# Integer-quantised cross-attention followed by routed experts on one NeuronCore

A Trainium2 kernel in raw Bass, and a series of changes to it. Each change is traced through the code, then its result is given.

The kernel projects tokens and context with split FP16 operands, quantises queries, keys and values, and runs cross-attention over eight query tiles of sixteen heads before a routed expert layer. In attention PE forms scores in PSUM, DVE scales them into `staged` and takes the row minimum, and ACT's Exp writes integer probabilities into four rotating `p_int` buffers. SP transposes these by DMA, every fourth head as packed byte pairs that Pool unpacks, and PE multiplies the results in `p_T` with the values. Pool also copies the next queries into `q_now` and normalises the previous tile's rows. Dependencies between engines are ordered by hand-placed semaphores, such as `exp_done`, `probsT_in`, `pv_done` and `q_now_ready`, whose counts grow with the tile and the head.

## The inputs

The reference program's inputs, by name, type and shape:

~~~text
x: float32 [2, 512, 512]
ctx_2048: float32 [2, 1024, 512]
L0_xattn_Wq: float32 [512, 512]
L0_xattn_bq: float32 [512]
L0_xattn_Wkv: float32 [512, 1024]
L0_xattn_bkv: float32 [1024]
L0_xattn_Wp: float32 [512, 512]
L0_xattn_bp: float32 [512]
L0_ffn_Wg: float32 [8, 512, 512]
L0_ffn_Wu: float32 [8, 512, 512]
L0_ffn_Wd: float32 [8, 512, 512]
L0_ffn_Wr: float32 [512, 8]
L0_ffn_temperature: float32 [1]
~~~

## The kernel

This version passes the check below. Parts that the changes do not touch are left out, as marked.

~~~python
import concourse.bass as bass
from concourse import mybir
from contextlib import ExitStack
import numpy as np
F32, F16, BF16 = mybir.dt.float32, mybir.dt.float16, mybir.dt.bfloat16
U8, I16, I32 = mybir.dt.uint8, mybir.dt.int16, mybir.dt.int32
ALU = mybir.AluOpType
ACT = mybir.ActivationFunctionType
AX = mybir.AxisListType
P = 128
T, S, D = 1024, 2048, 512
H, HD = 16, 32
HQ = 8
E, F = 8, 512
HALF = T // 2
DK = D // P
QT, KT = T // P, S // P
SG = S // 512
WS = 64.0
PS = 2.0 ** 14
SUBNORMAL = 2.0 ** 24
Q_BANKS = (4, 5, 7, 3)
LN255 = float(np.log(255.0))
HALVES = (slice(0, 2), slice(2, 4))
PASSES = ((0, 0), (0, 1), (1, 0))
LN_EPS = 1e-5
RSQRT_GUESS = 0x5F3759DF
GOLDEN_CENTER = float(1.0 / np.e)
GOLDEN_LOWER = float(0.5 - np.log(4.0 / 3.0))
GOLDEN_UPPER = 0.5
class Steps:
    def __init__(self, engine, sem, base=0, passed=None):
        self.engine, self.sem, self.base, self.n, self.passed = engine, sem, base, 0, passed
    def mark(self, instruction):
        self.n += 1
        instruction.then_inc(self.sem, 1)
        return self.n
    def after(self, n):
        self.engine.wait_ge(self.sem, self.base + n)
    def link(self, instruction):
        self.mark(instruction)
        self.engine.wait_ge(self.sem, self.base + self.n)
        if self.passed:
            self.passed()
def before(k, n):
    return max(k - n, 0) if isinstance(k, int) else k - n
def xattn_moe(nc, A_x, A_ctx, A_wq, A_bq, A_wkv, A_bkv, A_wp, A_bp, A_wg, A_wu, A_wd, A_wr, A_temp, out):
# ... lines 48 to 51 left out
    x1_rows = nc.dram_tensor("x1_rows", (T, 2 * D), F16, kind="Internal").ap()
    w_rows = [w.rearrange("e (c p) n -> e p c n", p=P) for w in (A_wg, A_wu, A_wd)]
    ctx = ExitStack()
    with ctx:
        def sb(name, shape, dt=F32):
            return ctx.enter_context(nc.sbuf_tensor(name, shape, dt))
        def sem(name):
            return ctx.enter_context(nc.semaphore(name))
# ... lines 60 to 65 left out
        values_region = sb("values_region", [P, KT * D // 2])
        def view(region, at, words, dt, pattern=None, **dims):
            v = region[:, at:at + words]
            if dt != F32:
                v = v.bitcast(dt)
            return v.rearrange(pattern, **dims) if pattern else v
# ... lines 72 to 87 left out
        k_deq = [view(values_region, 1024 + 512 * n, 512, F32, "p (h d) -> p h d", h=H) for n in range(2)]
        k_int = [view(values_region, 2048 + 256 * n, 256, I16, "p (h d) -> p h d", h=H) for n in range(2)]
        x_norm = view(values_region, 2560, 512, F32)
        x_hl = view(values_region, 3072, 512, F16, "p (l d) -> p l d", l=2)
        bp_all = view(values_region, 3584, 512, F32)
        q_cut = [view(work, 12288 + 512 * n, 512, F16, "p (h r d) -> p h r d", h=H, r=2) for n in range(2)]
        q_i16 = [view(work, 13312 + 256 * n, 256, I16, "p (h d) -> p h d", h=H) for n in range(2)]
        v_i16 = view(work, 0, DK * S // 2, I16, "p (m k) -> p m k", m=DK)
        v_T_int = view(work, 4096, DK * S // 2, F16, "p (m k) -> p m k", m=DK)
        p_int = [view(work, 1024 * n, 1024, I16) for n in range(3)] + [view(work, 3072, 512, U8, "p (k c) -> p c k", c=2)]
        p_bits = [view(work, 1024 * n, 1024, F16) for n in range(3)] + [view(work, 3072, 512, I16)]
        pair_T = view(work, 3584, 512, I16, "p (t q) -> p t q", t=KT // 2)
        pair_bytes = view(work, 3584, 512, U8, "p (t q c) -> p c t q", t=KT // 2, c=2)
        staged = [view(spare, 6144 + 2048 * n, 2048, F32) for n in range(2)]
        p_T = [view(work, 4096 + 1024 * n, 1024, F16, "p (t q) -> p t q", t=KT) for n in range(4)]
        p_T_int = view(work, 4096 + 3072, 1024, I16, "p (c t q) -> p c t q", t=KT // 2, c=2)
        att = view(work, 8192, 512, F32)
        att_hl = view(work, 8704, 512, F16, "p (l d) -> p l d", l=2)
        att_T = view(work, 9216, 512, F16, "p (k t) -> p k t", k=2 * DK)
        q_now = view(work, 9728, 512, F16, "p (h q) -> p h q", h=H // 2)
        wp_hl = view(work, 10240, 2048, F16, "p (l c n) -> p l c n", l=2, c=DK)
        x1 = view(work, 12288, 512, F32)
        x1_norm = view(work, 12800, 512, F32)
        x1_hl = view(work, 13312, 512, F16, "p (l d) -> p l d", l=2)
        g_gt, g_eq = (view(work, 10240 + 512 * n, 512, F32, "p (t a b) -> p t a b", t=QT, a=E) for n in range(2))
        tok_w = view(work, 11264, QT * E * 5 // 2, BF16, "p (t e c) -> p t e c", t=QT, e=E)
        slot = view(work, 11424, QT * E, F32, "p (t e) -> p t e", t=QT)
        masks = view(work, 11488, (QT + 1) * E // 2, BF16)
        mask = masks[:, 0:QT * E].rearrange("p (t e) -> p t e", t=QT)
# ... lines 117 to 122 left out
        x_sel = [view(work, 4096 + 2048 * c, 2048, F16, "p (s n) -> p s n", s=DK) for c in range(2)]
        select = view(work, 8192, 2048, BF16, "p (t s) -> p t s", t=QT)
        e_work = resid[:, :, :].rearrange("p t d -> p (t d)")
        tanh_g = [view(e_work, 512 * n, 512, F32) for n in range(2)]
        gate_1 = [view(e_work, 1024 + 512 * n, 512, F32) for n in range(2)]
        hidden = [view(e_work, 2048 + 512 * n, 512, F32) for n in range(2)]
        scratch = sb("scratch", [P, P])
        bias_hl = sb("bias_hl", [P, 2, D], F16)
        bias_one = sb("bias_one", [P, P], F16)
        bv_col = sb("bv_col", [P, DK])
        wr_raw = sb("wr_raw", [P, DK, E])
        wr_hl = sb("wr_hl", [P, 2, DK, E], F16)
        temp = sb("temp", [P, 1])
        r_temp = sb("r_temp", [P, 1])
        k_amax, k_step, k_rstep = (sb(n, [P, H]) for n in ("k_amax", "k_step", "k_rstep"))
        v_part = sb("v_part", [P, DK, SG])
        v_amax, v_step, v_rstep, v_fold = (sb(n, [P, DK]) for n in ("v_amax", "v_step", "v_rstep", "v_fold"))
        ln_stats = sb("ln_stats", [P, QT, 6])
        ln_mv = sb("ln_mv", [P, QT, 2])
# ... lines 142 to 170 left out
        psum = ctx.enter_context(nc.psum_tensor("psum", [P, 8, 512], F32))
        def bank(b):
            return psum[:, b, :]
# ... lines 174 to 186 left out
        v_out = [sem(f"v_out{b}") for b in range(2)]
        ln_summed, ln_ready, x_norm_ready, x_hi, x_cut, xT_in, x_biased = (
            sem(n) for n in ("ln_summed", "ln_ready", "x_norm_ready", "x_hi", "x_cut", "xT_in", "x_biased"))
        wq_hi, wq_ready, wp_hi, wp_ready = (
            sem(n) for n in ("wq_hi", "wq_ready", "wp_hi", "wp_ready"))
        q_full = sem("q_full")
        q_out, q_cut_ready, qT_in = ([sem(f"{n}{b}") for b in range(2)] for n in ("q_out", "q_cut_ready", "qT_in"))
        scores_full, scores_taken, bias_made, exp_done = (
            sem(n) for n in ("scores_full", "scores_taken", "bias_made", "exp_done"))
        pv_done, unpacked = sem("pv_done"), sem("unpacked")
        probsT_in = [sem(f"probsT_in{b}") for b in range(4)]
        att_ready, att_cut, attT_in = (sem(n) for n in ("att_ready", "att_cut", "attT_in"))
        proj_full, proj_out, x1_added, x1T_in = (sem(n) for n in ("proj_full", "proj_out", "x1_added", "x1T_in"))
        att_hi, x1_normed, x1_hi, x1_cut = sem("att_hi"), sem("x1_normed"), sem("x1_hi"), sem("x1_cut")
        q_now_ready, x1_stats, pool_passed = (sem(n) for n in ("q_now_ready", "x1_stats", "pool_passed"))
        deviation_ready = sem("deviation_ready")
        logits_full = sem("logits_full")
        neg_exp, dist_ready, dist_exp = sem("neg_exp"), sem("dist_ready"), sem("dist_exp")
        tri_ready = sem("tri_ready")
        mask_ready, count_full, n_ready = sem("mask_ready"), sem("count_full"), sem("n_ready")
        w_in = [sem(f"w_in{m}") for m in range(3)]
        w_hi = [sem(f"w_hi{m}") for m in range(3)]
        w_ready = [sem(f"w_ready{m}") for m in range(3)]
        select_ready, list_full, slots_ready = sem("select_ready"), sem("list_full"), sem("slots_ready")
# ... lines 211 to 221 left out
        def _(sp):
            def passed():
                sp.sem_inc(sp_passed, 1)
            def load_ctx(g):
                sp.dma_start(ctx_raw, ctx_g[bass.ds(g, 1)].rearrange("a p s d -> (a p) s d")).then_inc(ctx_in, 16)
            load_ctx(0)
            with nc.allow_non_contiguous_dma("small constants"):
                for row in (0, 32):
                    sp.dma_start(bias_raw[row:row + 1, 0, :], A_bkv[0:D].unsqueeze(0)).then_inc(bias_in, 16)
                    sp.dma_start(bias_raw[row:row + 1, 1, :], A_bq.unsqueeze(0)).then_inc(bias_in, 16)
                sp.dma_start(wkv_raw[:, :, 0:D], wkv_v[:, :, 0:D]).then_inc(wkv_in[0], 16)
                sp.dma_start(bv_col[:, :], A_bkv[D:2 * D].rearrange("(m p) -> p m", p=P)).then_inc(small_in, 16)
                sp.dma_start(wkv_raw[:, :, D:2 * D], wkv_v[:, :, D:2 * D]).then_inc(wkv_in[1], 16)
            def transpose_ctx(g):
                for t in range(DK):
                    if t in (0, DK // 2):
                        sp.wait_ge(ctx_cut, 2 * g + t // 2 + 1)
                        passed()
                    sp.dma_start_transpose(ctx_T[:, bass.ds(g, 1), t].rearrange("p a k t -> p (a k) t"),
                                           ctx_hl[:, t].rearrange("p l d -> p (l d)")).then_inc(ctxT_in[t], 16)
            def transpose_keys(i, b):
                sp.wait_ge(k_cut_ready[b], i + 1)
                passed()
                sp.dma_start_transpose(key_parts[:, :, bass.ds(i * 2 * P + b * P, P)], k_cut[b].rearrange("p h r d -> p (h r d)")
                                       ).then_inc(kT_in[b], 16)
            def transpose_x(j):
                sp.wait_ge(x_cut, j + 1)
                passed()
                sp.dma_start_transpose(tok_T[:, :, bass.ds(j * P, P)], x_hl.rearrange("p l d -> p (l d)")).then_inc(xT_in, 16)
            def key_pair(i):
                transpose_keys(i, 0)
                transpose_keys(i, 1)
                transpose_x(i)
# ... lines 255 to 275 left out
            for b in range(2):
                sp.wait_ge(kT_in[b], 16 * KT // 2)
            sp.wait_ge(xT_in, 16 * QT)
            sp.wait_ge(x_biased, QT)
# ... lines 280 to 290 left out
            def load_weights(k, e, matrices=range(3)):
                for m in matrices:
                    sp.wait_ge(w_ready[m], k)
                    passed()
                    src = w_rows[m][bass.ds(e, 1)].rearrange("a p c n -> (a p) c n")
                    sp.dma_start(w_raw[m], src).then_inc(w_in[m], 16)
            def transpose_attention(j):
                sp.wait_ge(att_cut, j + 1)
                passed()
                sp.dma_start_transpose(att_T, att_hl.rearrange("p l d -> p (l d)")).then_inc(attT_in, 16)
            def store_rows(j):
                sp.wait_ge(x1_cut, j + 1)
                passed()
                rows = x1_hl.rearrange("p l d -> p (l d)")
                sp.dma_start_transpose(tok_T[:, :, bass.ds(j * P, P)], rows).then_inc(x1T_in, 16)
                sp.dma_start(x1_rows[bass.ds(j * P, P), :], rows).then_inc(rows_stored, 16)
                sp.dma_start(out_rows[bass.ds(j * P, P), :], x1).then_inc(stored, 16)
            def transpose_tile(i, first, after_rows):
                for h in range(H):
                    u = H * i + h
                    sp.wait_ge(exp_done, u + 1)
                    passed()
                    if not first or h >= 4:
                        if h % 4 == 3:
                            sp.wait_ge(unpacked, 4 * i + h // 4)
                        else:
                            sp.wait_ge(pv_done, u - 3)
                        passed()
                    sp.dma_start_transpose(pair_T if h % 4 == 3 else p_T[h % 4], p_bits[h % 4]).then_inc(probsT_in[h % 4], 16)
                    if first and h in (9, 11, 13):
                        sp.wait_ge(v_rounded, DK)
                        load_weights(0, 0, [(h - 9) // 2])
                    if h == 2 and after_rows:
                        store_rows(i - 2)
                    if h == 3 and not first:
                        transpose_attention(i - 1)
            transpose_tile(0, True, False)
            transpose_tile(1, False, False)
# ... lines 329 to 333 left out
            def transpose_selected(i, par):
                for t in range(DK):
                    sp.wait_ge(gathered[par][t], 16 * i + 16)
                    if t == 0:
                        sp.wait_ge(up_full, DK * before(2 * i + par, 1))
                    passed()
                    sp.dma_start_transpose(x_sel_T[par][:, t], x_sel[par][:, t, :]).then_inc(selT_in[par], 16)
# ... lines 341 to 359 left out
        def _(pool):
            def passed():
                pool.sem_inc(pool_passed, 1)
            own = Steps(pool, pool_step)
# ... lines 364 to 383 left out
            def rsqrt_steps(own, var, y, t):
                own.link(nc.gpsimd.tensor_scalar(var, var, LN_EPS, None, ALU.add))
                own.link(nc.gpsimd.tensor_scalar(y.bitcast(I32), var.bitcast(I32), -0.5, float(RSQRT_GUESS), ALU.mult, ALU.add))
                for _ in range(3):
# ... lines 388 to 390 left out
                    own.link(nc.gpsimd.tensor_tensor(y, y, t, ALU.mult))
            def row(j):
                return resid[:, bass.ds(j, 1), :].rearrange("p a d -> p (a d)")
            def keys_low(j):
                for b in range(2):
                    pool.wait_ge(k_hi, 2 * j + b + 1)
                    nc.gpsimd.tensor_tensor(k_cut[b][:, :, 1, :], k_deq[b], k_cut[b][:, :, 0, :], ALU.subtract
                                            ).then_inc(k_cut_ready[b], 1)
            def x_low(j):
                pool.wait_ge(x_hi, j + 1)
                nc.gpsimd.tensor_tensor(x_hl[:, 1, :], x_norm, x_hl[:, 0, :], ALU.subtract).then_inc(x_cut, 1)
                nc.gpsimd.tensor_tensor(row(j), row(j), bp_all, ALU.add).then_inc(x_biased, 1)
            keys_low(0)
            pool.wait_ge(ln_summed, 1)
            own.mark(nc.gpsimd.tensor_copy(ln_mean[:, :], ln_mv[:, :, 0]))
            own.link(nc.gpsimd.tensor_copy(ln_a[:, :], ln_mv[:, :, 1]))
            rsqrt_steps(own, ln_a[:, :], ln_rstd[:, :], ln_b[:, :])
            pool.sem_inc(ln_ready, 1)
            pool.wait_ge(small_in, 64)
            x_low(0)
            with pool.Fori(1, QT) as j:
                keys_low(j)
                x_low(j)
            def queries_now(i, second):
                pairs = slice(DK * second, DK * second + DK)
                nc.gpsimd.tensor_copy(q_now[:, pairs, :], q_int[:, pairs, bass.ds(i * P, P)]).then_inc(q_now_ready, 1)
            norm_steps = 15
            def attention_lo(j):
                pool.wait_ge(att_hi, j + 1)
                nc.gpsimd.tensor_tensor(att_hl[:, 1, :], att, att_hl[:, 0, :], ALU.subtract).then_inc(att_cut, 1)
            def unpack(i, h, first=False):
                pool.wait_ge(probsT_in[3], 64 * i + 16 * (h // 4 + 1))
                passed()
                if not first:
                    pool.wait_ge(pv_done, H * i + h - 3)
                    passed()
                nc.gpsimd.tensor_copy(p_T_int, pair_bytes).then_inc(unpacked, 1)
            def add_rows(j, half):
                columns = slice(256 * half, 256 * half + 256)
                pool.wait_ge(proj_out, 2 * j + half + 1)
                passed()
                nc.gpsimd.tensor_tensor(x1[:, columns], x1[:, columns], row(j)[:, columns], ALU.add).then_inc(x1_added, 1)
            def deviation(j):
                pool.wait_ge(x1_stats, j + 1)
                passed()
                own = Steps(pool, pool_step, norm_base + norm_steps * j, passed)
                own.link(nc.gpsimd.tensor_copy(ln1_var[:, :], ln1_mv[:, 1:2]))
                rsqrt_steps(own, ln1_var[:, :], ln1_y[:, :], ln1_t[:, :])
                assert own.n == norm_steps
            def normalise(j):
                deviation(j)
                nc.gpsimd.tensor_scalar(x1_norm, x1, ln1_mv[:, 0:1], ln1_y[:, :], ALU.subtract, ALU.mult).then_inc(x1_normed, 1)
                pool.wait_ge(x1_hi, j + 1)
                nc.gpsimd.tensor_tensor(x1_hl[:, 1, :], x1_norm, x1_hl[:, 0, :], ALU.subtract).then_inc(x1_cut, 1)
            def next_queries(i, second):
                pool.wait_ge(scores_full, 2 * H * (i - 1) + H * (1 + second))
                passed()
                queries_now(i, second)
            pool.wait_ge(wq_ready, 1)
            pool.wait_ge(qT_in[0], 16)
            queries_now(0, 0)
            queries_now(0, 1)
            own.base, own.n = own.base + own.n, 0
            pool.wait_ge(wp_hi, DK)
            for c in range(DK):
                own.link(nc.gpsimd.tensor_scalar(wp_raw[:, c, :], wp_raw[:, c, :], v_fold[:, c:c + 1], None, ALU.mult))
                nc.gpsimd.tensor_tensor(wp_hl[:, 1, c, :], wp_raw[:, c, :], wp_hl[:, 0, c, :], ALU.subtract).then_inc(wp_ready, 1)
            for b in range(2):
                pool.wait_ge(qT_in[b], 16 * QT // 2)
            unpack(0, 3, True)
            next_queries(1, 0)
            unpack(0, 7)
            unpack(0, 11)
            norm_base = own.base + own.n
            with pool.Fori(0, QT - 2) as j:
                next_queries(j + 1, 1)
                unpack(j, 15)
                attention_lo(j)
                unpack(j + 1, 3)
                next_queries(j + 2, 0)
                add_rows(j, 0)
                unpack(j + 1, 7)
                add_rows(j, 1)
                unpack(j + 1, 11)
                normalise(j)
            next_queries(QT - 1, 1)
            unpack(QT - 2, 15)
            attention_lo(QT - 2)
            unpack(QT - 1, 3)
            add_rows(QT - 2, 0)
            unpack(QT - 1, 7)
            add_rows(QT - 2, 1)
            unpack(QT - 1, 11)
            deviation(QT - 2)
            pool.sem_inc(deviation_ready, 1)
            unpack(QT - 1, 15)
            def gather(i, par):
                k = 2 * i + par
                pool.wait_ge(slots_ready, k + 1)
                pool.wait_ge(selT_in[par], 64 * i)
                passed()
                for t in range(DK):
                    nc.gpsimd.indirect_dma_start(
                        x_sel[par][:, t, :], None, x1_rows, bass.IndirectOffsetOnAxis(ap=slot_tok[par][:, t:t + 1], axis=0)
                    ).then_inc(gathered[par][t], 16)
            def scatter(i, par):
                k = 2 * i + par
                for t in range(DK):
# ... lines 499 to 503 left out
                    nc.gpsimd.indirect_dma_start(
                        out_rows, bass.IndirectOffsetOnAxis(ap=slot_tok[par][:, t:t + 1], axis=0), y_out[:, t, :], None,
                        compute_op=ALU.add).then_inc(y_added[t], 16)
            def experts(k0):
                i0 = k0 // 2
# ... lines 509 to 527 left out
        def _(act):
# ... lines 529 to 535 left out
            def wkv_high(n):
                act.wait_ge(wkv_in[n], 16)
                part = slice(n * D, (n + 1) * D)
                for half in HALVES:
                    nc.scalar.activation(wkv_hl[:, 0, half, part], wkv_raw[:, half, part], ACT.Copy, scale=WS).then_inc(wkv_hi, 1)
            ctx_high(0)
            act.wait_ge(const_ready, 3)
            act.wait_ge(bias_in, 64)
            nc.scalar.activation(bias_hl[0:1, :, :], bias_raw[0:1, :, :], ACT.Copy, scale=WS).then_inc(bias_cut, 1)
            wkv_high(0)
            nc.scalar.activation(bias_hi[32:33, :, :], bias_raw[32:33, :, :], ACT.Copy, scale=WS).then_inc(bias_cut, 1)
            wkv_high(1)
            act.wait_ge(small_in, 64)
            def key_group(g, following):
                for t in range(DK):
# ... lines 551 to 555 left out
                    nc.scalar.activation(v_T[:, t, bass.ds(g * 512, 512)], bank(2 + b), ACT.Identity,
                                         bias=bv_col[:, t:t + 1], scale=1.0 / WS).then_inc(v_out[b], 1)
                    if b:
                        j = 2 * g + t // 2
# ... lines 560 to 566 left out
            act.wait_ge(wq_in, 16)
            nc.scalar.activation(wq_hl[:, 0], wq_raw, ACT.Copy, scale=WS).then_inc(wq_hi, 1)
            key_group(SG - 1, False)
            act.wait_ge(v_scaled, 2)
            act.wait_ge(wp_in, 16)
            with act.Fori(0, QT // 2) as i:
                nc.scalar.activation(v_i16[:, bass.ds(i, 1), :].rearrange("p a k -> p (a k)"),
                                     v_T[:, bass.ds(i, 1), :].rearrange("p a k -> p (a k)"), ACT.Copy,
                                     scale=v_rstep[:, bass.ds(i, 1)]).then_inc(v_rounded, 1)
                nc.scalar.activation(wp_hl[:, 0, bass.ds(i, 1), :].rearrange("p a n -> p (a n)"),
                                     wp_raw[:, bass.ds(i, 1), :].rearrange("p a n -> p (a n)"), ACT.Copy,
                                     scale=v_fold[:, bass.ds(i, 1)]).then_inc(wp_hi, 1)
                for b in range(2):
                    act.wait_ge(q_out[b], i + 1)
# ... lines 581 to 583 left out
            def cut_weights(k, par, m):
                act.wait_ge(w_in[m], 16 * k + 16)
                nc.scalar.activation(w_hl[par][m][:, 0], w_raw[m], ACT.Copy, scale=WS).then_inc(w_hi[m], 1)
            def cut_attention(j):
                act.wait_ge(att_ready, 2 * j + 2)
                nc.scalar.activation(att_hl[:, 0, :], att, ACT.Copy).then_inc(att_hi, 1)
            def cut_rows(j):
                act.wait_ge(x1_normed, j + 1)
                act.wait_ge(x1T_in, 16 * j)
                act.wait_ge(rows_stored, 16 * j)
                nc.scalar.activation(x1_hl[:, 0, :], x1_norm, ACT.Copy).then_inc(x1_hi, 1)
            def take_projection(j, half):
                if half == 0:
                    act.wait_ge(stored, 16 * j)
                act.wait_ge(proj_full, 2 * j + half + 1)
                nc.scalar.activation(x1[:, 256 * half:256 * half + 256], bank(7)[:, 256:512], ACT.Copy, scale=1.0 / PS).then_inc(proj_out, 1)
            def attention_tile(i, first, after_rows):
                for h in range(H):
                    u = H * i + h
                    act.wait_ge(bias_made, u + 1)
                    if not first or h >= 4:
                        act.wait_ge(probsT_in[h % 4], 64 * i + 16 * (h // 4))
                    scores = staged[h % 2].rearrange("p (c k) -> p c k", c=2) if h % 4 == 3 else staged[h % 2]
                    nc.scalar.activation(p_int[h % 4], scores, ACT.Exp, bias=exp_bias[:, h % 2:h % 2 + 1], scale=-1.0,
                                         accum_out=p_sum[:, h:h + 1]).then_inc(exp_done, 1)
                    if h == 1 and after_rows:
                        cut_rows(i - 2)
                    if h == 3 and not first:
                        cut_attention(i - 1)
                    if h in (8, 12) and not first:
                        take_projection(i - 1, h // 12)
            attention_tile(0, True, False)
            attention_tile(1, False, False)
# ... lines 617 to 622 left out
            cut_weights(0, 0, 1)
            act.wait_ge(wp_ready, DK)
            cut_weights(0, 0, 2)
            cut_rows(QT - 1)
            act.wait_ge(logits_full, 1)
            nc.scalar.activation(g_inh[:, :, :], bank(2)[:, 0:QT * E].rearrange("p (t e) -> p t e", t=QT), ACT.Exp,
                                 scale=r_temp[:, 0:1]).then_inc(neg_exp, 1)
            act.wait_ge(dist_ready, 1)
            nc.scalar.activation(g_fb[:, :, :], g_dist[:, :, :], ACT.Exp, scale=-1.0 / 0.3).then_inc(dist_exp, 1)
            nc.scalar.activation(g_w[:, :, :], g_dist[:, :, :], ACT.Exp, scale=-1.0 / 0.1).then_inc(dist_exp, 1)
            def expert(i, par, following):
                k = 2 * i + par
                def hidden_hi(f):
                    act.wait_ge(hidden_ready[f % 2], 2 * k + f // 2 + 1)
                    nc.scalar.activation(hid_T[par][:, 0, f, :], hidden[f % 2], ACT.Copy).then_inc(hid_hi, 1)
                for f in range(DK):
# ... lines 639 to 641 left out
                    act.wait_ge(hidden_ready[f % 2], 2 * k + f // 2)
                    nc.scalar.activation(tanh_g[f % 2], bank(f % 2), ACT.Tanh, scale=0.5 / WS).then_inc(tanh_ready, 1)
                    if following and f in (1, 2):
                        cut_weights(k + 1, 1 - par, f - 1)
# ... lines 646 to 669 left out
        def _(dve):
            own = Steps(dve, dve_step)
            def heads(v):
                return v.rearrange("p (h d) -> p h d", h=H)
            def each(v):
                return v.unsqueeze(2).to_broadcast([P, H, HD])
            def ctx_low(g):
                for n, half in enumerate(HALVES):
                    dve.wait_ge(ctx_hi, 2 * g + n + 1)
                    dve.sem_inc(dve_passed, 1)
                    nc.vector.tensor_tensor(ctx_hl[:, half, 1, :], ctx_raw[:, half, :], ctx_hl[:, half, 0, :], ALU.subtract
                                            ).then_inc(ctx_cut, 1)
            def wkv_low(n):
                part = slice(n * D, (n + 1) * D)
                for m, half in enumerate(HALVES):
                    dve.wait_ge(wkv_hi, 2 * n + m + 1)
                    nc.vector.scalar_tensor_tensor(wkv_hl[:, 1, half, part], wkv_raw[:, half, part], WS, wkv_hl[:, 0, half, part],
                                                   ALU.mult, ALU.subtract).then_inc(wkv_ready, 1)
# ... lines 688 to 712 left out
            def x_statistics(n, own):
                dve.wait_ge(x_in[n], 16)
                for t in range(n * QT // 2, (n + 1) * QT // 2):
                    own.mark(nc.vector.bn_stats(ln_stats[:, t, :], resid[:, t, :]))
                if n == 1:
                    dve.wait_ge(dve_step, own.base + own.n)
                    for t in range(QT):
                        ins = nc.vector.bn_aggr(ln_mv[:, t, :], ln_stats[:, t, :])
                    ins.then_inc(ln_summed, 1)
            def key_group(g, base, following, first=False):
                own = Steps(dve, dve_step, base)
                for t in range(DK):
# ... lines 725 to 761 left out
            def query_pair(i, i2):
                own = Steps(dve, dve_step, head + 2 * query_steps * i)
                for b in range(2):
                    q_bank = bank(Q_BANKS[2 * i2 + b])
                    quantum = q_quantum[:, bass.ds(2 * i + b, 1), :].rearrange("p a h -> p (a h)")
                    dve.wait_ge(q_full, 2 * i + b + 1)
                    own.link(nc.vector.tensor_reduce(q_amax[:, :], heads(q_bank), AX.X, ALU.max, apply_absolute_value=True))
                    own.link(nc.vector.tensor_scalar(quantum, q_amax[:, :], q_scale / WS / 127.0, 1e-8, ALU.mult, ALU.max))
# ... lines 770 to 786 left out
            def invert_sums(i, n, own):
                dve.wait_ge(exp_done, H * i + HQ * n + HQ)
                own.mark(nc.vector.reciprocal(p_rsum[:, :], p_sum[:, HQ * n:HQ * n + HQ]))
            def divide(i, n, own):
                dve.wait_ge(dve_step, own.base + own.n)
                dve.wait_ge(pv_done, H * i + HQ * n + HQ)
                if n == 0:
                    dve.wait_ge(att_cut, i)
                these = slice(HQ * n, HQ * n + HQ)
                nc.vector.scalar_tensor_tensor(heads(att)[:, these, :], bank(6 + n)[:, 0:HQ * HD].rearrange("p (h d) -> p h d", h=HQ),
                                               SUBNORMAL, p_rsum[:, :].unsqueeze(2).to_broadcast([P, HQ, HD]), ALU.mult, ALU.mult
                                               ).then_inc(att_ready, 1)
            def add_projection(j, half, source):
                columns = slice(256 * half, 256 * half + 256)
                dve.wait_ge(proj_full, 2 * j + half + 1)
                nc.vector.scalar_tensor_tensor(x1[:, columns], source, 1.0 / PS, resid[:, bass.ds(j, 1), columns].rearrange("p a d -> p (a d)"),
                                               ALU.mult, ALU.add).then_inc(x1_added, 1)
            def half_statistics(j, half, own):
                dve.wait_ge(x1_added, 2 * j + half + 1)
                own.mark(nc.vector.bn_stats(ln1_stats[:, half, :], x1[:, 256 * half:256 * half + 256]))
            def mean_and_variance():
                nc.vector.bn_aggr(ln1_mv[:, :], ln1_stats[:, :, :].rearrange("p n s -> p (n s)")).then_inc(x1_stats, 1)
            def cut_weights(k, par, m):
                dve.wait_ge(w_hi[m], k + 1)
                nc.vector.scalar_tensor_tensor(w_hl[par][m][:, 1], w_raw[m], WS, w_hl[par][m][:, 0],
                                               ALU.mult, ALU.subtract).then_inc(w_ready[m], 1)
            def attention_tile(i, base, first):
                own = Steps(dve, dve_step, base)
                for h in range(H):
                    u = H * i + h
                    if h == 4 and not first:
                        divide(i - 1, 1, own)
                    if h == 12:
                        divide(i, 0, own)
                    if h in (11, 15) and not first:
                        half_statistics(i - 1, h // 15, own)
                        statistics = own.n
                    if h == 0:
                        own.link(nc.vector.tensor_copy(q_step_now[:, :], q_step[:, bass.ds(i, 1), :].rearrange("p a h -> p (a h)")))
                    if not first or h >= 2:
                        dve.wait_ge(exp_done, u - 1)
                    for c in range(2):
                        slot = (2 * h + c) % 3
                        dve.wait_ge(scores_full, 2 * u + c + 1)
                        nc.vector.tensor_scalar(
                            staged[h % 2][:, 1024 * c:1024 * c + 1024], psum[:, 2 * slot:2 * slot + 2, :].rearrange("p b k -> p (b k)"),
                            q_step_now[:, h:h + 1], None, ALU.mult, ALU.min, accum_out=s_low[:, h % 2, c:c + 1]).then_inc(scores_taken, 1)
                    if h == 11 or h == 3 and not first:
                        invert_sums(i if h == 11 else i - 1, h // 11 ^ 1, own)
                    dve.wait_ge(scores_taken, 2 * u + 2)
                    nc.vector.scalar_tensor_tensor(exp_bias[:, h % 2:h % 2 + 1], s_low[:, h % 2, 0:1], s_low[:, h % 2, 1:2], ln255[:, :],
                                                   ALU.min, ALU.add).then_inc(bias_made, 1)
                    if h == 15 and not first:
                        own.after(statistics)
                        dve.sem_inc(dve_passed, 1)
                        mean_and_variance()
                return own.n
# ... lines 844 to 850 left out
            def rows_low(j):
                dve.wait_ge(x1_hi, j + 1)
                nc.vector.tensor_tensor(x1_hl[:, 1, :], x1_norm, x1_hl[:, 0, :], ALU.subtract).then_inc(x1_cut, 1)
# ... lines 854 to 876 left out
            own.link(nc.vector.tensor_scalar(y, y, 1.0 / scale, None, ALU.mult))
            nc.vector.tensor_scalar(x1_norm, x1, mean, y, ALU.subtract, ALU.mult).then_inc(x1_normed, 1)
            rows_low(QT - 1)
            cut_weights(0, 0, 2)
            def tokens(v):
                return v.unsqueeze(2).to_broadcast([P, QT, E])
# ... lines 883 to 937 left out
            def select_tokens(own, e, first_slot):
                own.link(nc.vector.tensor_scalar(slot_now[:, :], slot[:, :, bass.ds(e, 1)].rearrange("p t a -> p (t a)"),
                                                 float(-first_slot), None, ALU.add))
                for t in range(QT):
                    ins = nc.vector.tensor_scalar(select[:, t, :], slot_row[:, :], slot_now[:, t:t + 1], None, ALU.is_equal)
                ins.then_inc(select_ready, 1)
            def slots(own, i, par):
                k = 2 * i + par
# ... lines 946 to 949 left out
                own.mark(nc.vector.tensor_copy(slot_tok[par][:, :], slot_tok_f[:, :]))
                nc.vector.tensor_reduce(slot_w[par][:, :], parts[:, :, 2:5], AX.X, ALU.add).then_inc(slots_ready, 1)
            def expert(i, par, base, e, first_slot, following):
                own = Steps(dve, dve_step, base)
                k = 2 * i + par
                after = (i, 1) if par == 0 else (i + 1, 0)
                def hidden_lo(f):
                    dve.wait_ge(hid_hi, DK * k + f + 1)
                    nc.vector.tensor_tensor(hid_T[par][:, 1, f, :], hidden[f % 2], hid_T[par][:, 0, f, :], ALU.subtract
                                            ).then_inc(hid_cut, 1)
# ... lines 960 to 999 left out
        def _(pe):
            def product(out, lhs, rhs, pieces=range(DK), start=True, stop=True):
                terms = [(c, a, b) for c in pieces for a, b in PASSES]
                for n, (c, a, b) in enumerate(terms):
                    ins = nc.tensor.matmul(out, lhs(a, c), rhs(b, c), start=start and n == 0, stop=stop and n == len(terms) - 1)
                return ins
            def add_bias(out, n):
                return nc.tensor.matmul(out, bias_one[0:33, :], bias_hl[0:33, n, :], start=False, stop=True)
# ... lines 1008 to 1035 left out
            with pe.Fori(0, QT // 4) as i:
                for n in range(4):
# ... lines 1038 to 1044 left out
                    product(bank(Q_BANKS[n]), lambda a, c: tok_T[:, a * DK + c, bass.ds(t * P, P)], lambda b, c: wq_hl[:, b, c, :], stop=False)
                    add_bias(bank(Q_BANKS[n]), 1).then_inc(q_full, 1)
                for b in range(2):
                    pe.wait_ge(q_out[b], 2 * i + 1)
            for b in range(2):
                pe.wait_ge(kT_in[b], 16 * KT // 2)
            def values(i, h, after=False):
                n = h // HQ
                if h % HQ == 0:
                    pe.wait_ge(att_ready, 2 * i + n)
                if h in (6, 10) and after:
                    pe.wait_ge(proj_out, 2 * (i - 1) + (1 if h == 6 else 2))
                if not after and h == 0:
                    pe.wait_ge(vT_in, 16 * DK)
                if h % 4 == 3:
                    pe.wait_ge(unpacked, 4 * i + h // 4 + 1)
                else:
                    pe.wait_ge(probsT_in[h % 4], 64 * i + 16 * (h // 4 + 1))
                at = h % HQ * HD
                for t in range(KT):
                    ins = nc.tensor.matmul(bank(6 + n)[:, at:at + HD], p_T[h % 4][:, t, :],
                                           v_int[:, t, h * HD:h * HD + HD], start=t == 0, stop=t == KT - 1)
                ins.then_inc(pv_done, 1)
            def project(out, j, first, columns):
                if first:
                    pe.wait_ge(wp_ready, DK)
                    pe.wait_ge(attT_in, 16 * j + 16)
                return product(out, lambda a, c: att_T[:, a * DK + c, :], lambda b, c: wp_hl[:, b, c, columns])
            def after_attention(j, h):
                if h in (8, 9, 12, 13):
                    half, piece = (h - 8) // 4, h % 4
                    if piece == 0:
                        pe.wait_ge(proj_out, 2 * j + half)
                    ins = project(bank(7)[:, 256 + piece * P:256 + piece * P + P], j, h == 8,
                                  slice(256 * half + piece * P, 256 * half + piece * P + P))
                    if piece:
                        ins.then_inc(proj_full, 1)
            def scores(i, h, first):
                u = H * i + h
                rows = slice(64 * (h % 2), 64 * (h % 2) + 64)
                if h % (H // 2) == 0:
                    pe.wait_ge(q_now_ready, 2 * i + h // (H // 2) + 1)
                if first and h == 0:
                    for b in range(2):
                        pe.wait_ge(q_out[b], QT // 2)
                for c in range(2):
                    n = 2 * h + c
                    if n >= 3:
                        pe.wait_ge(scores_taken, 2 * u + c - 2)
                    elif not first:
                        pe.wait_ge(scores_taken, 2 * u + c - (1, 1, 4)[n])
                    for piece in (2 * c, 2 * c + 1):
                        ins = nc.tensor.matmul(bank(2 * (n % 3) + piece % 2), q_now[rows, h // 2, :],
                                               key_parts[rows, h // 2, piece * 512:piece * 512 + 512], start=True, stop=True)
                    ins.then_inc(scores_full, 1)
            def attention_tile(i, first):
                for h in range(H):
                    scores(i, h, first)
                    if h >= 4:
                        values(i, h - 4, not first)
                    elif not first:
                        values(i - 1, h - 4 + H, True)
                    if not first:
                        after_attention(i - 1, h)
# ... lines 1109 to 1111 left out
            def logits(t):
                return product(bank(2)[:, t * E:t * E + E], lambda a, c: tok_T[:, a * DK + c, t * P:t * P + P],
                               lambda b, c: wr_hl[:, b, c, :])
# ... lines 1115 to 1120 left out
            for half in range(2):
                project(bank(half)[:, 0:256], QT - 1, half == 0, slice(256 * half, 256 * half + 256)).then_inc(proj_full, 1)
            pe.wait_ge(x1T_in, 16 * QT)
            logits(QT - 1).then_inc(logits_full, 1)
            pe.wait_ge(mask_ready, 1)
            nc.tensor.matmul(bank(1)[:, 0:QT * E + E], earlier[:, :], masks, start=True, stop=False)
            for d in range(1, QT + 1):
                ins = nc.tensor.matmul(bank(1)[:, d * E:QT * E + E], ones[:, :], masks[:, 0:(QT + 1 - d) * E],
                                       start=False, stop=d == QT)
            ins.then_inc(count_full, 1)
            def list_slots(i, par, e):
                k = 2 * i + par
                pe.wait_ge(select_ready, k + 1)
                pe.wait_ge(slots_ready, k)
                for s in range(DK):
                    for t in range(QT):
                        ins = nc.tensor.matmul(bank(7)[:, 5 * s:5 * s + 5], select[:, t, s * P:s * P + P],
                                               tok_w[:, t, bass.ds(e, 1), :].rearrange("p a c -> p (a c)"),
                                               start=t == 0, stop=t == QT - 1)
                ins.then_inc(list_full, 1)
            def expert(i, par, e, following):
                k = 2 * i + par
# ... lines 1143 to 1158 left out
                def down_product(t, pieces):
                    return product(bank(4 + t % 3), lambda a, d: hid_T[par][:, a, d, t * P:t * P + P],
                                   lambda b, d: down[:, b, d, :], pieces=pieces, start=0 in pieces, stop=DK - 1 in pieces)
# ... lines 1162 to 1184 left out
_INS = ['x', 'ctx_2048', 'L0_xattn_Wq', 'L0_xattn_bq', 'L0_xattn_Wkv', 'L0_xattn_bkv', 'L0_xattn_Wp', 'L0_xattn_bp',
        'L0_ffn_Wg', 'L0_ffn_Wu', 'L0_ffn_Wd', 'L0_ffn_Wr', 'L0_ffn_temperature']
def kernel(**inputs):
# ... lines 1188 to 1193 left out
    for name in _INS:
        a = _np.ascontiguousarray(inputs[name])
        arrays[f"in_{name}_dram"] = a
        args.append(nc.dram_tensor(f"in_{name}_dram", a.shape, _mybir.dt.from_np(a.dtype), kind="ExternalInput").ap())
    out = nc.dram_tensor("out_0_dram", (2, 512, 512), _mybir.dt.float32, kind="ExternalOutput").ap()
# ... lines 1199 to 1202 left out
~~~

## The check

Each version is built for the chip and then run in the instruction-level simulator with its race detector on. The run must end, and the outputs must be finite and agree with the reference within bounds. A version can fail by a data race (a PSUM bank conflict among them), a semaphore race, a deadlock, NaN or inf, wrong values, a read of memory that it has not written, or a refusal by the build. The simulator fills memory that was never written with NaN and refuses most reads of bytes that still belong to an earlier tile.

## Change 1, to the kernel above

~~~diff
--- before.py
+++ after.py
@@ -603,8 +603,7 @@
                     act.wait_ge(bias_made, u + 1)
                     if not first or h >= 4:
                         act.wait_ge(probsT_in[h % 4], 64 * i + 16 * (h // 4))
-                    scores = staged[h % 2].rearrange("p (c k) -> p c k", c=2) if h % 4 == 3 else staged[h % 2]
-                    nc.scalar.activation(p_int[h % 4], scores, ACT.Exp, bias=exp_bias[:, h % 2:h % 2 + 1], scale=-1.0,
+                    nc.scalar.activation(p_int[h % 4], staged[h % 2], ACT.Exp, bias=exp_bias[:, h % 2:h % 2 + 1], scale=-1.0,
                                          accum_out=p_sum[:, h:h + 1]).then_inc(exp_done, 1)
                     if h == 1 and after_rows:
                         cut_rows(i - 2)
~~~

The change passes `staged[h % 2]` unsplit to the Exp activation for every head, while `p_int[3]` keeps its split, interleaved byte view. Two things are to be checked: whether `nc.scalar.activation` accepts a flat input beside the three-dimensional `p_int[3]`, and whether the elements of `staged` are paired with those of `p_int[3]` in the order that `pair_bytes` assumes.

`staged[h % 2]` is 2048 contiguous F32 words per partition. `p_int[3]` covers 2048 bytes as c = 2 with step 1 and k = 1024 with step 2. Both sides hold 2048 elements on 128 partitions. The Trainium skill's page on SBUF says that an operand is one start address with its own step and count pairs, beside a single channel count per instruction. Each side can therefore walk its own pattern, and the element counts are equal.

The removed `"p (c k) -> p c k"` placed element (c, k) at word 1024c + k, which is exactly the flat order. The output walks c outside k, so staged score 1024c + k still lands in byte 2k + c. After the transpose, partition p of block t holds word 128t + p, and `pair_bytes` sends its byte c to block 8c + t of `p_T[3]`. That is key 128(8c + t) + p, the row that `v_int` supplies for the block. `accum_out` still sums the same 2048 results.

Verdict: it passes the check.

Result: the version passed the check.

## Change 2, on top of change 1

~~~diff
--- before.py
+++ after.py
@@ -3,7 +3,7 @@
 from contextlib import ExitStack
 import numpy as np
 F32, F16, BF16 = mybir.dt.float32, mybir.dt.float16, mybir.dt.bfloat16
-U8, I16, I32 = mybir.dt.uint8, mybir.dt.int16, mybir.dt.int32
+I16, I32 = mybir.dt.int16, mybir.dt.int32
 ALU = mybir.AluOpType
 ACT = mybir.ActivationFunctionType
 AX = mybir.AxisListType
@@ -94,13 +94,10 @@
         q_i16 = [view(work, 13312 + 256 * n, 256, I16, "p (h d) -> p h d", h=H) for n in range(2)]
         v_i16 = view(work, 0, DK * S // 2, I16, "p (m k) -> p m k", m=DK)
         v_T_int = view(work, 4096, DK * S // 2, F16, "p (m k) -> p m k", m=DK)
-        p_int = [view(work, 1024 * n, 1024, I16) for n in range(3)] + [view(work, 3072, 512, U8, "p (k c) -> p c k", c=2)]
-        p_bits = [view(work, 1024 * n, 1024, F16) for n in range(3)] + [view(work, 3072, 512, I16)]
-        pair_T = view(work, 3584, 512, I16, "p (t q) -> p t q", t=KT // 2)
-        pair_bytes = view(work, 3584, 512, U8, "p (t q c) -> p c t q", t=KT // 2, c=2)
+        p_int = [view(work, 1024 * n, 1024, I16) for n in range(4)]
+        p_bits = [view(work, 1024 * n, 1024, F16) for n in range(4)]
         staged = [view(spare, 6144 + 2048 * n, 2048, F32) for n in range(2)]
         p_T = [view(work, 4096 + 1024 * n, 1024, F16, "p (t q) -> p t q", t=KT) for n in range(4)]
-        p_T_int = view(work, 4096 + 3072, 1024, I16, "p (c t q) -> p c t q", t=KT // 2, c=2)
         att = view(work, 8192, 512, F32)
         att_hl = view(work, 8704, 512, F16, "p (l d) -> p l d", l=2)
         att_T = view(work, 9216, 512, F16, "p (k t) -> p k t", k=2 * DK)
@@ -193,11 +190,12 @@
         q_out, q_cut_ready, qT_in = ([sem(f"{n}{b}") for b in range(2)] for n in ("q_out", "q_cut_ready", "qT_in"))
         scores_full, scores_taken, bias_made, exp_done = (
             sem(n) for n in ("scores_full", "scores_taken", "bias_made", "exp_done"))
-        pv_done, unpacked = sem("pv_done"), sem("unpacked")
+        pv_done = sem("pv_done")
         probsT_in = [sem(f"probsT_in{b}") for b in range(4)]
         att_ready, att_cut, attT_in = (sem(n) for n in ("att_ready", "att_cut", "attT_in"))
         proj_full, proj_out, x1_added, x1T_in = (sem(n) for n in ("proj_full", "proj_out", "x1_added", "x1T_in"))
         att_hi, x1_normed, x1_hi, x1_cut = sem("att_hi"), sem("x1_normed"), sem("x1_hi"), sem("x1_cut")
+        q_cleared = sem("q_cleared")
         q_now_ready, x1_stats, pool_passed = (sem(n) for n in ("q_now_ready", "x1_stats", "pool_passed"))
         deviation_ready = sem("deviation_ready")
         logits_full = sem("logits_full")
@@ -311,12 +309,9 @@
                     sp.wait_ge(exp_done, u + 1)
                     passed()
                     if not first or h >= 4:
-                        if h % 4 == 3:
-                            sp.wait_ge(unpacked, 4 * i + h // 4)
-                        else:
-                            sp.wait_ge(pv_done, u - 3)
+                        sp.wait_ge(pv_done, u - 3)
                         passed()
-                    sp.dma_start_transpose(pair_T if h % 4 == 3 else p_T[h % 4], p_bits[h % 4]).then_inc(probsT_in[h % 4], 16)
+                    sp.dma_start_transpose(p_T[h % 4], p_bits[h % 4]).then_inc(probsT_in[h % 4], 16)
                     if first and h in (9, 11, 13):
                         sp.wait_ge(v_rounded, DK)
                         load_weights(0, 0, [(h - 9) // 2])
@@ -418,19 +413,14 @@
             def attention_lo(j):
                 pool.wait_ge(att_hi, j + 1)
                 nc.gpsimd.tensor_tensor(att_hl[:, 1, :], att, att_hl[:, 0, :], ALU.subtract).then_inc(att_cut, 1)
-            def unpack(i, h, first=False):
-                pool.wait_ge(probsT_in[3], 64 * i + 16 * (h // 4 + 1))
-                passed()
-                if not first:
-                    pool.wait_ge(pv_done, H * i + h - 3)
+            def add_rows(j):
+                for half in range(2):
+                    columns = slice(256 * half, 256 * half + 256)
+                    pool.wait_ge(proj_out, 2 * j + half + 1)
                     passed()
-                nc.gpsimd.tensor_copy(p_T_int, pair_bytes).then_inc(unpacked, 1)
-            def add_rows(j, half):
-                columns = slice(256 * half, 256 * half + 256)
-                pool.wait_ge(proj_out, 2 * j + half + 1)
-                passed()
-                nc.gpsimd.tensor_tensor(x1[:, columns], x1[:, columns], row(j)[:, columns], ALU.add).then_inc(x1_added, 1)
+                    nc.gpsimd.tensor_tensor(x1[:, columns], x1[:, columns], row(j)[:, columns], ALU.add).then_inc(x1_added, 1)
             def deviation(j):
+                add_rows(j)
                 pool.wait_ge(x1_stats, j + 1)
                 passed()
                 own = Steps(pool, pool_step, norm_base + norm_steps * j, passed)
@@ -457,33 +447,17 @@
                 nc.gpsimd.tensor_tensor(wp_hl[:, 1, c, :], wp_raw[:, c, :], wp_hl[:, 0, c, :], ALU.subtract).then_inc(wp_ready, 1)
             for b in range(2):
                 pool.wait_ge(qT_in[b], 16 * QT // 2)
-            unpack(0, 3, True)
             next_queries(1, 0)
-            unpack(0, 7)
-            unpack(0, 11)
             norm_base = own.base + own.n
             with pool.Fori(0, QT - 2) as j:
                 next_queries(j + 1, 1)
-                unpack(j, 15)
                 attention_lo(j)
-                unpack(j + 1, 3)
                 next_queries(j + 2, 0)
-                add_rows(j, 0)
-                unpack(j + 1, 7)
-                add_rows(j, 1)
-                unpack(j + 1, 11)
                 normalise(j)
             next_queries(QT - 1, 1)
-            unpack(QT - 2, 15)
             attention_lo(QT - 2)
-            unpack(QT - 1, 3)
-            add_rows(QT - 2, 0)
-            unpack(QT - 1, 7)
-            add_rows(QT - 2, 1)
-            unpack(QT - 1, 11)
             deviation(QT - 2)
             pool.sem_inc(deviation_ready, 1)
-            unpack(QT - 1, 15)
             def gather(i, par):
                 k = 2 * i + par
                 pool.wait_ge(slots_ready, k + 1)
@@ -1055,10 +1029,7 @@
                     pe.wait_ge(proj_out, 2 * (i - 1) + (1 if h == 6 else 2))
                 if not after and h == 0:
                     pe.wait_ge(vT_in, 16 * DK)
-                if h % 4 == 3:
-                    pe.wait_ge(unpacked, 4 * i + h // 4 + 1)
-                else:
-                    pe.wait_ge(probsT_in[h % 4], 64 * i + 16 * (h // 4 + 1))
+                pe.wait_ge(probsT_in[h % 4], 64 * i + 16 * (h // 4 + 1))
                 at = h % HQ * HD
                 for t in range(KT):
                     ins = nc.tensor.matmul(bank(6 + n)[:, at:at + HD], p_T[h % 4][:, t, :],
~~~

The change drops the byte packing of every fourth head and `unpack`, treats all heads as I16, and moves `add_rows` into `deviation`. Two things are to be checked: whether the waits on `probsT_in[3]` and `pv_done` protect every reuse of the enlarged `p_int[3]` and of `p_T[3]`, and whether Pool's new order supplies `x1_added` and `q_now_ready` without a circular wait.

`p_int[3]` now fills words 3072–4095 of `work`; `p_T[0]` starts at 4096 and `p_T[3]` at 7168. ACT rewrites `p_int[3]` only once `probsT_in[3]` reaches `64 * i + 16 * (h // 4)`, the full 16 of every earlier transpose from it. SP refills `p_T[3]` for head u after `pv_done` reaches u - 3, which counts heads 0 to u - 4. Matmuls complete in program order, so the last reader has finished. Every reuse by a later head is covered. In tile 0 the first writes carry no such wait, and the lines that read `v_i16` and `v_T_int` there are left out. The kernel already needed the same order before the change: words 3072–4095 are block 3 of `v_i16`, whose first half ACT's head 3 already overwrote, and Pool's `unpack(0, 3, True)` overwrote `p_T[3]` behind the transpose that SP issues at this same point.

In trip j Pool issues `next_queries(j + 2, 0)` before `normalise(j)`. `add_rows(j)` awaits `proj_out` 2j + 1 and 2j + 2, which follow `proj_full` from PE's heads 9 and 13 of tile j + 1. Those need DVE no further than heads 8 and 12, ahead of DVE's `x1_added` waits at 11 and 15. `x1_hi` comes from ACT at head 1 of tile j + 2, whose first-half queries are already copied. Its second half, wanted at head 8, is copied at the start of trip j + 1, or right after the loop for the last tile. No circle closes.

Verdict: it passes the check.

Result: the version passed the check.

## Change 3, on top of change 2

~~~diff
--- before.py
+++ after.py
@@ -101,7 +101,6 @@
         att = view(work, 8192, 512, F32)
         att_hl = view(work, 8704, 512, F16, "p (l d) -> p l d", l=2)
         att_T = view(work, 9216, 512, F16, "p (k t) -> p k t", k=2 * DK)
-        q_now = view(work, 9728, 512, F16, "p (h q) -> p h q", h=H // 2)
         wp_hl = view(work, 10240, 2048, F16, "p (l c n) -> p l c n", l=2, c=DK)
         x1 = view(work, 12288, 512, F32)
         x1_norm = view(work, 12800, 512, F32)
@@ -126,6 +125,7 @@
         scratch = sb("scratch", [P, P])
         bias_hl = sb("bias_hl", [P, 2, D], F16)
         bias_one = sb("bias_one", [P, P], F16)
+        q_now = [view(work, 9728, 512, F16, "p (h q) -> p h q", h=HQ), bias_hl[:, :, :].rearrange("p n (h q) -> p (n h) q", h=HQ // 2)]
         bv_col = sb("bv_col", [P, DK])
         wr_raw = sb("wr_raw", [P, DK, E])
         wr_hl = sb("wr_hl", [P, 2, DK, E], F16)
@@ -408,7 +408,16 @@
                 x_low(j)
             def queries_now(i, second):
                 pairs = slice(DK * second, DK * second + DK)
-                nc.gpsimd.tensor_copy(q_now[:, pairs, :], q_int[:, pairs, bass.ds(i * P, P)]).then_inc(q_now_ready, 1)
+                for parity in range(2):
+                    rows = slice(64 * parity, 64 * parity + 64)
+                    nc.gpsimd.tensor_copy(q_now[second][rows, parity:HQ:2, :], q_int[rows, pairs, bass.ds(i * P, P)]).then_inc(q_now_ready, 1)
+                    pool.wait_ge(q_now_ready, 4 * i + 2 * second + parity + 1)
+                    passed()
+            def clear_queries(own, second):
+                for parity in range(2):
+                    rows = slice(64 - 64 * parity, 128 - 64 * parity)
+                    nc.gpsimd.memset(q_now[second][rows, parity:HQ:2, :], 0.0).then_inc(q_cleared, 1)
+                    pool.wait_ge(q_cleared, 2 * second + parity + 1)
             norm_steps = 15
             def attention_lo(j):
                 pool.wait_ge(att_hi, j + 1)
@@ -438,8 +447,8 @@
                 queries_now(i, second)
             pool.wait_ge(wq_ready, 1)
             pool.wait_ge(qT_in[0], 16)
+            clear_queries(own, 0)
             queries_now(0, 0)
-            queries_now(0, 1)
             own.base, own.n = own.base + own.n, 0
             pool.wait_ge(wp_hi, DK)
             for c in range(DK):
@@ -447,13 +456,21 @@
                 nc.gpsimd.tensor_tensor(wp_hl[:, 1, c, :], wp_raw[:, c, :], wp_hl[:, 0, c, :], ALU.subtract).then_inc(wp_ready, 1)
             for b in range(2):
                 pool.wait_ge(qT_in[b], 16 * QT // 2)
+            pool.wait_ge(q_full, QT)
+            pool.wait_ge(wp_ready, DK)
+            clear_queries(own, 1)
+            queries_now(0, 1)
             next_queries(1, 0)
             norm_base = own.base + own.n
             with pool.Fori(0, QT - 2) as j:
                 next_queries(j + 1, 1)
                 attention_lo(j)
+                pool.wait_ge(att_cut, j + 1)
+                passed()
                 next_queries(j + 2, 0)
                 normalise(j)
+                pool.wait_ge(x1_cut, j + 1)
+                passed()
             next_queries(QT - 1, 1)
             attention_lo(QT - 2)
             deviation(QT - 2)
@@ -1064,8 +1081,8 @@
                     elif not first:
                         pe.wait_ge(scores_taken, 2 * u + c - (1, 1, 4)[n])
                     for piece in (2 * c, 2 * c + 1):
-                        ins = nc.tensor.matmul(bank(2 * (n % 3) + piece % 2), q_now[rows, h // 2, :],
-                                               key_parts[rows, h // 2, piece * 512:piece * 512 + 512], start=True, stop=True)
+                        ins = nc.tensor.matmul(bank(2 * (n % 3) + piece % 2), q_now[h // HQ][:, h % HQ, :],
+                                               key_parts[:, h // 2, piece * 512:piece * 512 + 512], start=True, stop=True)
                     ins.then_inc(scores_full, 1)
             def attention_tile(i, first):
                 for h in range(H):
~~~

The change splits `q_now` into two zero-padded buffers, the second in `bias_hl`, contracts scores over all partitions, and adds Pool waits on `wp_ready`, `att_cut` and `x1_cut`. Two things are to be checked: whether `bias_hl` has no reader left when `clear_queries(own, 1)` writes it, and whether the waits in `scores` cover both parity copies and the cleared rows of each buffer.

`add_bias` is PE's reader of `bias_hl`, and its eight calls in the query loop each increment `q_full`. Matmuls complete in program order, and Pool waits for `q_full` 8 before `clear_queries(own, 1)`. The buffer has no such reader left.

`queries_now` now increments `q_now_ready` twice per buffer, four times per tile, while `scores` still awaits `2 * i + h // (H // 2) + 1`. At head 0 of tile 0 that is 1, which only the parity 0 copy supplies. Head 0 is safe: its slot takes rows 0–63 from that copy and rows 64–127 from a memset that Pool awaited first. Head 1 reads slot 1 of `q_now[0]` on all 128 partitions. Rows 64–127 come from the parity 1 copy, the second increment, and PE awaits `q_now_ready` again only at head 8. Its first matmul reads `work` unordered after that copy, a race.

A second fault follows later. Head 8 awaits 2, which buffer 0 alone satisfies, so `q_now[1]` is ordered after neither its copies nor its memsets. Head 1 is met first.

Verdict: it fails with a data race.

Result: the version failed with a data race.

~~~text
RaceCondition: Single-core race (core 0)
READ(work) without proper synchronization with prior op WRITE(work) which is Pool instruction #79, but this READ is only synchronized with Pool instructions through #78.
Prior Instruction I-1009 :  PL TensorCopy out=[dt.float16@work_set+1789056:[[27648, 64], [256, 4], [1, 128]]] in=[dt.float16@query_region_set+524288:[[8192, 64], [1024, 4], [1, 128]]]  update:S[q_now_ready]++1
Current Instruction I-4873 :  PE Matmult out=[dt.float32@psum_set+2048:[[4096, 128], [1, 512]]] in=[dt.float16@keys_region_set:[[16384, 128], [1, 512]], dt.float16@work_set+19584:[[27648, 128], [1, 128]]] start_tensor_calc=True stop_tensor_calc=True tile_size=(128, 128) tile_position=(0, 0) 
~~~
